# A change to a kernel

A Trainium2 kernel in raw Bass. Each change is traced through the code before it is run; then its result is given, and at the end why.

## The inputs

From the reference program:

~~~python
kernel_name = 'mk_flamingo_gated_d1_seqx_r4_d77ec5'
~~~

The reference program's inputs, by name, type and shape:

~~~text
x: float32 [4, 512, 512]
itok_BxS_13_99985: int32 [4, 512]
ctx_2048: float32 [4, 512, 512]
g_xattn: float32 [1]
g_ffn: float32 [1]
L0_ffn_w_gate: float32 [2048, 512]
L0_ffn_w_up: float32 [2048, 512]
L0_ffn_w_down: float32 [512, 2048]
~~~

## The kernel

This version passes the check below. Parts that the changes do not touch are left out, as marked.

~~~python
from contextlib import ExitStack
import concourse.bass as bass
from concourse import mybir
F32 = mybir.dt.float32
F32R = mybir.dt.float32r
BF16 = mybir.dt.bfloat16
I32 = mybir.dt.int32
ALU = mybir.AluOpType
ACT = mybir.ActivationFunctionType
AX_X = mybir.AxisListType.X
P = 128
T = 2048
D = 512
F = 2048
E = 4
NT = T // P
DC = D // P
FC = F // P
NQ = F // 512
VOCAB = 25000
PER_EXPERT = VOCAB // E
NI = NT + E - 1
N_LEAD = NT - 3
LN_EPS = 1e-5
Q_EPS = 1e-5
QB = 128.0
MAGIC = 12582912.0
HAD_SCALE = float(F) ** -0.5
C_ID, C_H, C_TRI, C_ONE, C_IOTA = 0, P, 2 * P, 3 * P, 4 * P
C_TOK, C_ROW = 5 * P, 5 * P + NT
C_PART, C_N = 5 * P + 2 * NT, 5 * P + 2 * NT + 4
def ds(i, n=1):
    return bass.ds(i, n)
class Steps:
    def __init__(self, eng, sem, base=0):
        self.eng, self.sem, self.base, self.n = eng, sem, base, 0
    def did(self, ins):
        ins.then_inc(self.sem, 1)
        self.n += 1
        return self.n
    def wait(self, number=None):
        self.eng.wait_ge(self.sem, self.base + (self.n if number is None else number))
def gated_moe_bitnet_kernel(nc, x, ids, ctxt, wgate, wup, wdown, gates, consts, out):
    with ExitStack() as persistent:
        def sb(name, shape, dt, stack=persistent):
            return stack.enter_context(nc.sbuf_tensor(name, shape, dt))
        def sem(name):
            return persistent.enter_context(nc.semaphore(name))
# ... lines 49 to 91 left out
        xn = scratch[:, 0:2, :]
        sil = scratch[:, 2, :]
        act = scratch[:, 3, :]
        xT_hi = sb("xT_hi", [P, D], F32R, early)
        xT_lo = sb("xT_lo", [P, D], F32R, early)
        aT_hi = sb("aT_hi", [P, D], F32R, early)
        aT_lo = sb("aT_lo", [P, D], F32R, early)
        idt = sb("idt", [P, NT], I32, early)
        member = sb("member", [P, E, NT], F32, early)
        total = sb("total", [P, E * NT], F32, early)
        incl = sb("incl", [P, E * NT], F32, early)
        excl = sb("excl", [P, E * NT], F32, early)
        place = sb("place", [P, E, NT], F32, early)
        pos = sb("pos", [P, NT], F32, early)
        pos_i = sb("pos_i", [P, NT], I32, early)
        hi_i = sb("hi_i", [P, NT], I32, early)
        lo_i = sb("lo_i", [P, NT], I32, early)
        hi_f = sb("hi_f", [P, NT], F32, early)
        lo_f = sb("lo_f", [P, NT], BF16, early)
        iota_bf = sb("iota_bf", [P, P], BF16, early)
        pick_part = sb("pick_part", [P, NT, 2, NT], BF16, early)
        order_part = sb("order_part", [P, 2, NT], F32, early)
        start = sb("start", [P, E + 1], F32, early)
        start_i = sb("start_i", [P, E], I32, early)
        cut_i = sb("cut_i", [P, E], I32, early)
        cut = sb("cut", [P, E], F32, early)
        cut_row = sb("cut_row", [P, E], F32, early)
        cut_place = sb("cut_place", [P, E], F32, early)
        tile_e = sb("tile_e", [P, NT], F32, early)
        place_e = sb("place_e", [P, NT], F32, early)
        base_mask = sb("base_mask", [P, NT], F32, early)
        cut_mask = sb("cut_mask", [P, 3, 4], F32, early)
        weight = sb("weight", [P, NI], F32, early)
        tile_tab = sb("tile_tab", [P, NI], I32, early)
        exp_tab = sb("exp_tab", [P, NI], I32, early)
        early.close()
        late = ExitStack()
        xqT = sb("xqT", [P, 2, DC, P], BF16, late)
        sg = sb("sg", [P, 2, 512], F32, late)
        prod = sb("prod", [P, 2, FC, P], F32, late)
        bfly = sb("bfly", [P, FC, P], F32, late)
        mixed = sb("mixed", [P, 2, FC, P], F32, late)
        mT = sb("mT", [P, 2, 4, P], F32, late)
        y = sb("y", [P, 2, F], F32, late)
        yq = sb("yq", [P, 2, F], BF16, late)
        yqT = sb("yqT", [P, 2, 4, P], BF16, late)
        ymax_part = sb("ymax_part", [P, 2, 3], F32, late)
        ymax = sb("ymax", [P, 2], F32, late)
        yamax = sb("yamax", [P, 2], F32, late)
        yrec = sb("yrec", [P, 2], F32, late)
        yqs = sb("yqs", [P, 2], F32, late)
        yqs_minus = sb("yqs_minus", [P, 2], F32, late)
        out_s = sb("out_s", [P, NT], F32, late)
        res = sb("res", [P, 2, D], F32, late)
        late.close()
        bank = [persistent.enter_context(nc.psum_tensor(f"bank{b}", [P, 512], F32)) for b in range(8)]
        ps_xT, ps_h, ps_aT, ps_y, ps_rank, ps_order, ps_wsum = (bank[b] for b in (0, 1, 2, 3, 4, 5, 6))
        ps_y_last = bank[4]
        ps_gate, ps_up, ps_mT, ps_had, ps_yT, ps_down, ps_xqT = bank[0], (bank[1], bank[2]), *bank[3:8]
        yT_bf, xqT_bf = (b_[:, 0:D // 2].bitcast(BF16).rearrange("p (b m) -> p b m", m=P) for b_ in (ps_yT, ps_xqT))
        end_mT, end_had, end_yT, end_down = (ps_mT, ps_gate), (ps_had, ps_up[0]), (yT_bf, xqT_bf), (ps_down, ps_up[1])
        in_ids, in_small = sem("in_ids"), sem("in_small")
        in_slot = [sem(f"in_slot{c}") for c in range(4)]
        gathered = [sem(f"gathered{t}") for t in range(7)]
        dve_step, pool_step, act_step = sem("dve_step"), sem("pool_step"), sem("act_step")
        member_set, rank_done, picks_set, order_done, order_set = map(
            sem, ("member_set", "rank_done", "picks_set", "order_done", "order_set"))
        tables_set, tanh_done, id_bf_set = sem("tables_set"), sem("tanh_done"), sem("id_bf_set")
        ct_hi_set, ct_lo_set = sem("ct_hi_set"), sem("ct_lo_set")
        stats_set, rstd_set, xn_set = sem("stats_set"), sem("rstd_set"), sem("xn_set")
        xT_done, xT_hi_set, xT_lo_set = sem("xT_done"), sem("xT_hi_set"), sem("xT_lo_set")
        h_done, sil_set, act_set = sem("h_done"), sem("sil_set"), sem("act_set")
        aT_done, aT_hi_set, aT_lo_set = sem("aT_done"), sem("aT_hi_set"), sem("aT_lo_set")
        y_done, item_done = sem("y_done"), sem("item_done")
        wabs_set, wsum_done = sem("wabs_set"), sem("wsum_done")
        wclip_set, wq_set = sem("wclip_set"), sem("wq_set")
        fstats_set, frstd_set, xq_set = sem("fstats_set"), sem("frstd_set"), sem("xq_set")
        xamax_set, factors_set, xn2_set, xqs_set, xround_set = map(
            sem, ("xamax_set", "factors_set", "xn2_set", "xqs_set", "xround_set"))
        factor_c_set = sem("factor_c_set")
        pick_tile_set, row_picks_set = sem("pick_tile_set"), sem("row_picks_set")
        top_set, xrec_set, yamax_set, yrec_set = map(sem, ("top_set", "xrec_set", "yamax_set", "yrec_set"))
        xqT_done, xqT_set = sem("xqT_done"), sem("xqT_set")
        gate_done, up_done, sg_set, prod_set = sem("gate_done"), sem("up_done"), sem("sg_set"), sem("prod_set")
        mixed_set, mT_done, mT_set = sem("mixed_set"), sem("mT_done"), sem("mT_set")
        had_done, y_set = sem("had_done"), sem("y_set")
        yqs_set, yround_set, yq_set, yq_end_set = map(
            sem, ("yqs_set", "yround_set", "yq_set", "yq_end_set"))
        yT_done, yqT_set, down_done, res_set = sem("yT_done"), sem("yqT_set"), sem("down_done"), sem("res_set")
        stored = [sem("stored0"), sem("stored1")]
        res_free = sem("res_free")
        block = persistent.enter_context(nc.Block())
        W_DRAM = (wgate, wup, wdown)
        @block.sync
        def _(sp):
            sp.dma_start(idt[:, :], ids).then_inc(in_ids, 16)
            sp.dma_start(cst[:, :], consts).then_inc(in_small, 16)
            sp.dma_start(gate_in[:, :], gates).then_inc(in_small, 16)
            for e in range(E):
                sp.dma_start(stage[:, e, :], ctxt[:, e, :]).then_inc(in_slot[e], 16)
            for w in range(3):
                for c in range(4):
                    if w == 0:
                        sp.wait_ge(ct_lo_set, c + 1)
                    else:
                        sp.wait_ge(wq_set, 4 * (w - 1) + c + 1)
                    sp.dma_start(stage[:, c, :], W_DRAM[w][:, c, :]).then_inc(in_slot[c], 16)
        @block.gpsimd
        def _(pool):
            nc.gpsimd.memset(neg_half[:, :], -0.5).then_inc(pool_step, 1)
            nc.gpsimd.nop().then_inc(res_free, 1)
            nc.gpsimd.nop().then_inc(res_free, 1)
            pool.wait_ge(order_set, 1)
            n = 1
            def gather(t):
                pool.indirect_dma_start(out=xs[:, t, :], out_offset=None, in_=x,
                                        in_offset=bass.IndirectOffsetOnAxis(ap=order[:, t:t + 1], axis=0),
                                        bounds_check=T - 1).then_inc(gathered[min(t, 6)], 16)
            def item_scale(k, n):
                b = k % 2
                pool.wait_ge(stats_set, k + 1)
                nc.gpsimd.tensor_scalar(item_var[:, b:b + 1], item_mv[:, b, 1:2], 1.0, LN_EPS, ALU.mult,
                                        ALU.add).then_inc(pool_step, 1)
                pool.wait_ge(pool_step, n + 1)
                nc.gpsimd.tensor_tensor(item_rstd[:, b:b + 1], item_var[:, b:b + 1], neg_half[:, :],
                                        ALU.pow).then_inc(rstd_set, 1)
                return n + 1
            for t in range(4):
                gather(t)
            n = item_scale(0, n)
            gather(4)
# ... lines 223 to 228 left out
            for k in range(3, NI):
                n = item_scale(k, n)
            def ffn_scale(t, n):
                b = t % 2
                pool.wait_ge(fstats_set, t + 1)
                nc.gpsimd.tensor_scalar(ffn_var[:, b:b + 1], ffn_mv[:, b, 1:2], 1.0, LN_EPS, ALU.mult,
                                        ALU.add).then_inc(pool_step, 1)
                pool.wait_ge(pool_step, n + 1)
                nc.gpsimd.tensor_tensor(ffn_rstd[:, b:b + 1], ffn_var[:, b:b + 1], neg_half[:, :],
                                        ALU.pow).then_inc(pool_step, 1)
                pool.wait_ge(pool_step, n + 2)
                nc.gpsimd.tensor_scalar(ffn_shift[:, b:b + 1], ffn_mv[:, b, 0:1], ffn_rstd[:, b:b + 1], -1.0,
                                        ALU.mult, ALU.mult).then_inc(frstd_set, 1)
                return n + 2
            def x_int_scale(t):
                b = t % 2
                pool.wait_ge(xrec_set, t + 1)
                nc.gpsimd.tensor_scalar(xqs[:, b:b + 1], xrec[:, b:b + 1], QB, 1.0, ALU.mult,
                                        ALU.mult).then_inc(xqs_set, 1)
            def y_int_scale(t):
                b = t % 2
                pool.wait_ge(yamax_set, t + 1)
                nc.gpsimd.tensor_scalar(out_s[:, t:t + 1], yamax[:, b:b + 1], down_c[:, :], 1.0, ALU.mult, ALU.mult)
                pool.wait_ge(yrec_set, t + 1)
                nc.gpsimd.tensor_scalar(yqs[:, b:b + 1], yrec[:, b:b + 1], up_s[:, t:t + 1], QB, ALU.mult,
                                        ALU.mult).then_inc(yqs_set, 1)
            def ffn_factors(t):
                b = t % 2
                pool.wait_ge(xamax_set, t + 1)
                if t >= 2:
                    pool.wait_ge(sg_set, NQ * (t - 1))
                nc.gpsimd.tensor_scalar(gate_s[:, b:b + 1], xamax[:, b:b + 1], gate_c[:, :], 1.0, ALU.mult, ALU.mult)
                nc.gpsimd.tensor_scalar(up_s[:, t:t + 1], xamax[:, b:b + 1], up_c[:, :], 1.0, ALU.mult,
                                        ALU.mult).then_inc(factors_set, 1)
            n = ffn_scale(0, n)
            n = ffn_scale(1, n)
            x_int_scale(0)
            pool.wait_ge(factor_c_set, 1)
            ffn_factors(0)
            for t in range(NT + 4):
                if 3 <= t <= NT:
                    y_int_scale(t - 3)
                if t + 1 < NT:
                    ffn_factors(t + 1)
                    x_int_scale(t + 1)
                if t >= 4:
                    r = t - 4
                    pool.wait_ge(res_set, r + 1)
                    pool.indirect_dma_start(out=out, in_=res[:, r % 2, :], in_offset=None,
                                            out_offset=bass.IndirectOffsetOnAxis(ap=order[:, r:r + 1], axis=0),
                                            bounds_check=T - 1).then_inc(stored[r % 2], 16)
                    if r >= 1:
                        pool.wait_ge(stored[(r - 1) % 2], 16 * ((r - 1) // 2 + 1))
                        pool.nop().then_inc(res_free, 1)
                if t + 2 < NT:
                    n = ffn_scale(t + 2, n)
            pool.wait_ge(stored[0], 16 * (NT // 2))
            pool.wait_ge(stored[1], 16 * (NT // 2))
        @block.tensor
        def _(pe):
            def f32_transposes(bank_, src, done):
                for c in range(4):
                    last = nc.tensor.transpose(bank_[:, c * P:(c + 1) * P], src(c), ident)
                last.then_inc(done, 1)
            pe.wait_ge(in_small, 32)
            pe.wait_ge(member_set, 1)
            m = member[:, :, :].rearrange("p e t -> p (e t)")
            nc.tensor.matmul(ps_rank[:, 0:64], cst[:, C_TRI:C_TRI + P], m, start=True, stop=True)
            nc.tensor.matmul(ps_order[:, 64:128], cst[:, C_ONE:C_ONE + P], m, start=True,
                             stop=True).then_inc(rank_done, 1)
            pe.wait_ge(picks_set, 1)
            pe.wait_ge(row_picks_set, 1)
            for t in range(NT):
                last = nc.tensor.matmul(ps_wsum[:, 0:2 * NT], pick_row[:, t, :],
                                        pick_part[:, t, :, :].rearrange("p a t -> p (a t)"),
                                        start=(t == 0), stop=(t == NT - 1))
            last.then_inc(order_done, 1)
            def expert_of(k):
                return pe.value_load(exp_tab[0:1, ds(k)], min_val=0, max_val=E - 1)
            def product(bank_, lhs_hi, lhs_lo, e, done):
                last = None
                for c in range(DC):
                    cols = slice(c * P, (c + 1) * P)
                    for n, (l, r) in enumerate(((lhs_hi, ct_hi), (lhs_hi, ct_lo), (lhs_lo, ct_hi))):
                        last = nc.tensor.matmul(bank_[:, :], l[:, cols], r[:, ds(e * DC + c), :],
                                                start=(c == 0 and n == 0), stop=(c == DC - 1 and n == 2))
                last.then_inc(done, 1)
            def x_transposes(k, b):
                pe.wait_ge(xn_set, k + 1)
                f32_transposes(ps_xT, lambda c: xn[:, b, c * P:(c + 1) * P], xT_done)
            def up_product(k, b, first=False):
                e = expert_of(k)
                pe.wait_ge(ct_hi_set, e + 1)
                pe.wait_ge(ct_lo_set, e + 1)
                pe.wait_ge(xT_hi_set, k + 1)
                pe.wait_ge(xT_lo_set, k + 1)
                if not first:
                    pe.wait_ge(act_set, k)
                product(ps_h, xT_hi[:, :], xT_lo[:, :], e, h_done)
            def a_transposes(k):
                pe.wait_ge(act_set, k + 1)
                f32_transposes(ps_aT, lambda c: act[:, c * P:(c + 1) * P], aT_done)
            def down_product(k, bank_=ps_y):
                e = expert_of(k)
                pe.wait_ge(aT_hi_set, k + 1)
                pe.wait_ge(aT_lo_set, k + 1)
                product(bank_, aT_hi[:, :], aT_lo[:, :], e, y_done)
# ... lines 336 to 340 left out
            def round_(w, last=False):
                for i in range(6):
                    k = w * 6 + (i + 1)
                    up_product(k, (i + 1) % 2)
                    if i == 2:
                        pe.wait_ge(wabs_set, w * 4 + 4)
                        nc.tensor.matmul(ps_wsum[:, 0:4], cst[:, C_ONE:C_ONE + P],
                                         wabs[:, :], start=True, stop=True).then_inc(wsum_done, 1)
                    if not (last and i == 5):
                        x_transposes(k + 1, i % 2)
                    down_product(k - 1)
                    a_transposes(k)
            with pe.Fori(0, 2) as w:
                round_(w)
            round_(2, last=True)
            def x_int_transposes(t, b):
                pe.wait_ge(xq_set, t + 1)
                for c in range(DC):
                    last = nc.tensor.transpose(xqT_bf[:, c, :], xq[:, b, c * P:(c + 1) * P], ident_bf[:, :])
                last.then_inc(xqT_done, 1)
            def gate_up(t, b, n):
                if n == 0:
                    pe.wait_ge(xqT_set, t + 1)
                q = t * NQ + n
                if not (isinstance(q, int) and q == 0):
                    pe.wait_ge(sg_set, q)
                for c in range(DC):
                    last = nc.tensor.matmul(ps_gate[:, :], xqT[:, b, c, :],
                                            wq[:, 0, c * F + 512 * n:c * F + 512 * (n + 1)],
                                            start=(c == 0), stop=(c == DC - 1))
                last.then_inc(gate_done, 1)
                if not (isinstance(q, int) and q < 2):
                    pe.wait_ge(prod_set, q - 1)
                for c in range(DC):
                    last = nc.tensor.matmul(ps_up[n % 2][:, :], xqT[:, b, c, :],
                                            wq[:, 1, c * F + 512 * n:c * F + 512 * (n + 1)],
                                            start=(c == 0), stop=(c == DC - 1))
                last.then_inc(up_done, 1)
            def mix_transposes(t, b, n, bank_):
                if n % 2 == 0:
                    pe.wait_ge(mixed_set, t * 2 + (n // 2 + 1))
                f32_transposes(bank_, lambda c: mixed[:, b, 4 * n + c, :], mT_done)
            def hadamard(t, n, bank_):
                pe.wait_ge(mT_set, t * NQ + n + 1)
                for c in range(4):
                    last = nc.tensor.matmul(bank_[:, c * P:(c + 1) * P], mT[:, n % 2, c, :], had, start=True, stop=True)
                last.then_inc(had_done, 1)
            def y_transposes(t, b, m, bank_, end=False):
                if end:
                    pe.wait_ge(yq_end_set, (t - (NT - 2)) * NQ + (m + 1))
                else:
                    pe.wait_ge(yq_set, t * NQ + (m + 1))
                for g in range(4):
                    block_ = m * 4 + g
                    last = nc.tensor.transpose(bank_[:, g, :], yq[:, b, block_ * P:(block_ + 1) * P], ident_bf[:, :])
                last.then_inc(yT_done, 1)
            def down_product_int(t, m, bank_):
                pe.wait_ge(yqT_set, t * NQ + (m + 1))
                for g in range(4):
                    block_ = m * 4 + g
                    last = nc.tensor.matmul(bank_[:, :], yqT[:, m % 2, g, :], wq[:, 2, block_ * D:(block_ + 1) * D],
                                            start=(m == 0 and g == 0), stop=(m == 3 and g == 3))
                last.then_inc(down_done, 1)
            def body(t, b, gu=True, had_=True, down=True, down_last=True, xt=True):
                for n in range(NQ):
                    y_quarter, t_down, b_down = (down, t - 3, 1 - b) if n >= 2 else (down_last, t - 4, b)
                    m = (n - 2) % NQ
                    if had_:
                        mix_transposes(t - 2, b, n, ps_mT)
                    if y_quarter:
                        y_transposes(t_down, b_down, m, yT_bf)
                    if gu:
                        if isinstance(t, int) and t == 0 and n == 1:
                            pe.wait_ge(aT_lo_set, NI)
                        gate_up(t, b, n)
                    if xt and n == 3:
                        x_int_transposes(t + 1, 1 - b)
                    if had_:
                        q = (t - 2) * NQ + n
                        if not (isinstance(q, int) and q == 0):
# ... lines 421 to 426 left out
            def tail():
                A, B, C = NT - 3, NT - 2, NT - 1
# ... lines 429 to 464 left out
            for t in range(NT - 2, NT + 1):
                body(t, t % 2, gu=t < NT, xt=t < NT - 1)
            tail()
        @block.scalar
        def _(act_e):
# ... lines 470 to 480 left out
            def x_upper(k, b):
                act_e.wait_ge(xT_done, k + 1)
                nc.scalar.activation(xT_hi[:, :], ps_xT[:, :], ACT.Copy).then_inc(xT_hi_set, 1)
            def silu_h(k):
                act_e.wait_ge(h_done, k + 1)
                nc.scalar.activation(sil, ps_h[:, :], ACT.Silu).then_inc(sil_set, 1)
            def a_upper(k):
                act_e.wait_ge(aT_done, k + 1)
                nc.scalar.activation(aT_hi[:, :], ps_aT[:, :], ACT.Copy).then_inc(aT_hi_set, 1)
            def weight_abs(w, c):
                act_e.wait_ge(in_slot[c], w * 16 + 32)
                nc.scalar.activation(wq[:, 2, c * F:(c + 1) * F], stage[:, c, :], ACT.Abs,
                                     accum_out=wabs[:, c:c + 1]).then_inc(wabs_set, 1)
            def weight_round(w, c):
                act_e.wait_ge(wclip_set, w * 4 + (c + 1))
                act_e.wait_ge(ct_hi_set, E)
                nc.scalar.activation(wq[:, ds(w), c * F:(c + 1) * F].rearrange("p a n -> p (a n)"),
                                     stage[:, c, :], ACT.Copy, bias=-MAGIC).then_inc(wq_set, 1)
# ... lines 499 to 502 left out
            def ln_normalise(t, b):
                act_e.wait_ge(frstd_set, t + 1)
                act_e.wait_ge(ct_hi_set, E)
                nc.scalar.activation(xn2[:, b, :], xs[:, ds(t), :].rearrange("p a n -> p (a n)"), ACT.Identity,
                                     scale=ffn_rstd[:, b:b + 1], bias=ffn_shift[:, b:b + 1]).then_inc(xn2_set, 1)
            def ln_round(t, b):
                act_e.wait_ge(xqs_set, t + 1)
                nc.scalar.activation(xn2[:, b, :], xn2[:, b, :], ACT.Copy, bias=MAGIC,
                                     scale=xqs[:, b:b + 1]).then_inc(xround_set, 1)
            def x_int_evacuate(t, b):
                act_e.wait_ge(xqT_done, t + 1)
                nc.scalar.activation(xqT[:, b, :, :], xqT_bf[:, :, :], ACT.Copy).then_inc(xqT_set, 1)
# ... lines 515 to 537 left out
            def y_round(b, m):
                quarter = y[:, b, 512 * m:512 * (m + 1)]
                nc.scalar.activation(quarter, quarter, ACT.Copy, bias=MAGIC,
                                     scale=yqs[:, b:b + 1]).then_inc(yround_set, 1)
            def mT_evacuate(t, n, bank_):
                q = t * NQ + n
                act_e.wait_ge(mT_done, q + 1)
                if not (isinstance(q, int) and q < 2):
                    act_e.wait_ge(had_done, q - 1)
                nc.scalar.activation(mT[:, n % 2, :, :].rearrange("p c m -> p (c m)"), bank_[:, :],
                                     ACT.Copy).then_inc(mT_set, 1)
            def yqT_evacuate(t, m, bank_):
                q = t * NQ + m
                act_e.wait_ge(yT_done, q + 1)
                if not (isinstance(q, int) and q < 2):
                    act_e.wait_ge(down_done, q - 1)
                nc.scalar.activation(yqT[:, m % 2, :, :], bank_[:, :, :], ACT.Copy, scale=-1.0,
                                     bias=QB - 1).then_inc(yqT_set, 1)
            def y_evacuate(t, b, n, bank_):
                act_e.wait_ge(had_done, t * NQ + n + 1)
                nc.scalar.activation(y[:, b, 512 * n:512 * (n + 1)], bank_[:, :], ACT.Copy).then_inc(y_set, 1)
            def y_cut(t, b, m):
                act_e.wait_ge(yround_set, t * NQ + m + 1)
                nc.scalar.activation(yq[:, b, 512 * m:512 * (m + 1)], y[:, b, 512 * m:512 * (m + 1)], ACT.Relu,
                                     scale=-1.0, bias=relu_top[:, :]).then_inc(yq_set, 1)
            def body(t, b, gu=True, had_=True, rnd=True, rnd_last=True, down=True, down_last=True, xt=True):
                for n in range(NQ):
                    rounding, t_rnd, b_rnd = (rnd, t - 3, 1 - b) if n >= 1 else (rnd_last, t - 4, b)
                    m = (n - 1) % NQ
                    if had_:
                        mT_evacuate(t - 2, n, ps_mT)
                    if down if n >= 2 else down_last:
                        yqT_evacuate(t - 3 if n >= 2 else t - 4, (n - 2) % NQ, yT_bf)
                    if rounding and n != 1:
                        y_round(b_rnd, m)
                    if gu:
                        q = t * NQ + n
                        act_e.wait_ge(gate_done, q + 1)
                        if not (isinstance(q, int) and q < 2):
                            act_e.wait_ge(prod_set, q - 1)
                        if n == 0:
                            act_e.wait_ge(factors_set, t + 1)
                        nc.scalar.activation(sg[:, n % 2, :], ps_gate[:, :], ACT.Silu,
                                             scale=gate_s[:, b:b + 1]).then_inc(sg_set, 1)
                    if rounding and n == 1:
# ... lines 583 to 594 left out
            def tail():
                A, B, C = NT - 3, NT - 2, NT - 1
# ... lines 597 to 608 left out
                for t in (B, C):
                    for m in range(1 if t == B else 0, NQ):
                        yqT_evacuate(t, m, end_yT[m % 2])
            act_e.wait_ge(top_set, 1)
# ... lines 613 to 618 left out
            for t in range(NT - 2, NT + 1):
                body(t, t % 2, gu=t < NT, xt=t < NT - 1)
            tail()
        @block.vector
        def _(dve):
            tt, ts, stt = nc.vector.tensor_tensor, nc.vector.tensor_scalar, nc.vector.scalar_tensor_tensor
            st = Steps(dve, dve_step)
            nc.vector.memset(relu_top[:, :], MAGIC + QB - 1).then_inc(top_set, 1)
# ... lines 627 to 630 left out
            st.wait()
            st.did(ts(member[:, 0, :], member[:, 1, :], -1.0, 1.0, ALU.mult, ALU.add))
            for e in range(1, E - 1):
                last = tt(member[:, e, :], member[:, e, :], member[:, e + 1, :], ALU.subtract)
            last.then_inc(member_set, 1)
            def ct_lower(e):
                dve.wait_ge(ct_hi_set, e + 1)
                hi = ct_hi[:, e * DC:(e + 1) * DC, :].rearrange("p c n -> p (c n)")
                lo = ct_lo[:, e * DC:(e + 1) * DC, :].rearrange("p c n -> p (c n)")
                tt(lo, stage[:, e, :], hi.bitcast(F32), ALU.subtract).then_inc(ct_lo_set, 1)
            dve.wait_ge(in_small, 32)
            nc.vector.tensor_copy(ident_bf[:, :], ident).then_inc(id_bf_set, 1)
# ... lines 643 to 645 left out
            st.wait()
            st.did(nc.vector.tensor_tensor_scan(excl[:, :], incl[:, :], total[:, :], 0.0, ALU.mult, ALU.add))
            st.wait()
            st.did(tt(excl[:, :], excl[:, :], total[:, :], ALU.subtract))
            st.wait()
            pl = place[:, :, :].rearrange("p e t -> p (e t)")
            st.did(tt(pl, ps_rank[:, 0:64], excl[:, :], ALU.add))
            st.wait()
            st.did(tt(pl, pl, member[:, :, :].rearrange("p e t -> p (e t)"), ALU.mult))
            st.wait()
            st.did(nc.vector.tensor_reduce(pos[:, :], place[:, :, :].rearrange("p e t -> p t e"), AX_X, ALU.add))
            st.wait()
            st.did(nc.vector.tensor_copy(pos_i[:, :], pos[:, :]))
# ... lines 659 to 664 left out
            st.wait()
            tt(pick_tile[:, :, :], cst[:, C_IOTA:C_IOTA + NT].unsqueeze(1).to_broadcast([P, NT, NT]),
               hi_f[:, :].unsqueeze(2).to_broadcast([P, NT, NT]), ALU.is_equal).then_inc(pick_tile_set, 1)
            st.did(tt(pick_row, iota_bf[:, :].unsqueeze(1).to_broadcast([P, NT, P]),
                      lo_f[:, :].unsqueeze(2).to_broadcast([P, NT, P]), ALU.is_equal))
            dve.wait_ge(pick_tile_set, 1)
            tt(pick_part[:, :, 0, :], pick_tile[:, :, :],
               cst[:, C_IOTA:C_IOTA + NT].unsqueeze(2).to_broadcast([P, NT, NT]), ALU.mult).then_inc(picks_set, 1)
            dve.wait_ge(order_done, 1)
            st.did(nc.vector.tensor_copy(order_part[:, :, :].rearrange("p a t -> p (a t)"), ps_wsum[:, 0:2 * NT]))
            st.wait()
            stt(order[:, :], order_part[:, 0, :], float(P), order_part[:, 1, :], ALU.mult,
                ALU.add).then_inc(order_set, 1)
            ct_lower(0)
            row0 = cst[:, C_ROW:C_ROW + NT]
# ... lines 680 to 689 left out
            for e in range(2, E):
                st.wait()
                st.did(stt(tile_e[:, :], row0, start[:, e:e + 1], tile_e[:, :], ALU.is_ge, ALU.add))
                st.did(stt(place_e[:, :], places, start[:, e:e + 1], place_e[:, :], ALU.is_ge, ALU.add))
            st.wait()
            st.did(tt(base_mask[:, :], place_e[:, :], tile_e[:, :], ALU.is_equal))
            st.did(ts(cut[:, :], cut_i[:, :], float(NT - 1), None, ALU.min))
            st.wait()
            st.did(ts(cut_row[:, :], cut[:, :], float(P), None, ALU.mult))
            st.wait()
            st.did(ts(cut_place[:, :], cut_row[:, :], part, None, ALU.add))
            st.wait()
            st.did(tt(cut_mask[:, :, 0], cut_place[:, 1:E], start[:, 1:E], ALU.is_ge))
            st.did(tt(cut_mask[:, :, 1], cut_place[:, 1:E], start[:, 2:E + 1], ALU.is_lt))
            st.did(tt(cut_mask[:, :, 2], cut_row[:, 1:E], start[:, 1:E], ALU.not_equal))
            st.wait()
            st.did(tt(cut_mask[:, :, 3], cut_mask[:, :, 0], cut_mask[:, :, 1], ALU.mult))
            st.wait()
            st.did(tt(cut_mask[:, :, 3], cut_mask[:, :, 3], cut_mask[:, :, 2], ALU.mult))
            st.wait()
            dve.wait_ge(tanh_done, 1)
            g = tanh_g[:, 0:1]
            L, X = N_LEAD, N_LEAD + E - 1
# ... lines 713 to 723 left out
            def tile_of(k):
                if isinstance(k, int) and k < N_LEAD:
                    return k
                return dve.value_load(tile_tab[0:1, ds(k)], min_val=0, max_val=NT - 1)
            def rows(tau):
                return xs[:, ds(tau), :].rearrange("p a n -> p (a n)")
            def stats(k, b, s, tau=None):
                tau = tile_of(k) if tau is None else tau
                s.did(nc.vector.bn_stats(item_stats[:, b, :], rows(tau)))
                s.wait()
                nc.vector.memset(spacer[:, :], 0.0)
                nc.vector.bn_aggr(item_mv[:, b, :], item_stats[:, b, :]).then_inc(stats_set, 1)
            def normalise(k, b, tau=None):
                tau = tile_of(k) if tau is None else tau
                dve.wait_ge(rstd_set, k + 1)
                dve.wait_ge(stats_set, k + 1)
                ts(xn[:, b, :], rows(tau), item_mv[:, b, 0:1], item_rstd[:, b:b + 1], ALU.subtract,
                   ALU.mult).then_inc(xn_set, 1)
            def x_lower(k, b):
                dve.wait_ge(xT_hi_set, k + 1)
                tt(xT_lo[:, :], ps_xT[:, :], xT_hi[:, :].bitcast(F32), ALU.subtract).then_inc(xT_lo_set, 1)
            def act_mul(k):
                dve.wait_ge(sil_set, k + 1)
                tt(act, ps_h[:, :], sil, ALU.mult).then_inc(act_set, 1)
            def a_lower(k):
                dve.wait_ge(aT_hi_set, k + 1)
                tt(aT_lo[:, :], ps_aT[:, :], aT_hi[:, :].bitcast(F32), ALU.subtract).then_inc(aT_lo_set, 1)
            def update(k, bank_=ps_y, tau=None):
                tau = tile_of(k) if tau is None else tau
                dve.wait_ge(y_done, k + 1)
                stt(rows(tau), bank_[:, :], weight[:, ds(k)], rows(tau), ALU.mult, ALU.add).then_inc(item_done, 1)
            dve.wait_ge(gathered[0], 16)
            stats(0, 0, st)
# ... lines 757 to 770 left out
            def ln_stats(t, b, s):
                s.did(nc.vector.bn_stats(ffn_stats[:, b, :], rows(t)))
            def ln_aggregate(t, b, s):
                s.wait()
                nc.vector.memset(spacer[:, :], 0.0)
                nc.vector.bn_aggr(ffn_mv[:, b, :], ffn_stats[:, b, :]).then_inc(fstats_set, 1)
            def ln_max(t, b, s):
                dve.wait_ge(xn2_set, t + 1)
                return s.did(nc.vector.tensor_reduce(xmax[:, b:b + 1], xn2[:, b, :], AX_X, ALU.max,
                                                     apply_absolute_value=True))
            def ln_clip(b, s, max_step):
                s.wait(max_step)
                ts(xamax[:, b:b + 1], xmax[:, b:b + 1], Q_EPS, None, ALU.max).then_inc(xamax_set, 1)
            def ln_reciprocal(t, b):
                dve.wait_ge(xamax_set, t + 1)
                nc.vector.reciprocal(xrec[:, b:b + 1], xamax[:, b:b + 1]).then_inc(xrec_set, 1)
            def ln_quantise(t, b):
                dve.wait_ge(xround_set, t + 1)
                ts(xq[:, b, :], xn2[:, b, :], MAGIC, QB - 1, ALU.subtract, ALU.min).then_inc(xq_set, 1)
            def round_(w, s, last=False):
                for i in range(6):
# ... lines 792 to 797 left out
                    def clip_above(c):
                        return s.did(ts(stage[:, c, :], stage[:, c, :], wscale[:, ds(w)], 1.0, ALU.mult, ALU.min))
                    if i >= 3:
                        clip_step = clip_above(c)
                    act_mul(k)
                    if last and i == 5:
                        ln_quantise(0, 0)
                    else:
                        x_lower(k + 1, 1 - b)
                    if i == 2:
                        dve.wait_ge(wsum_done, w + 1)
                        s.did(nc.vector.tensor_reduce(wsum[:, ds(w)], ps_wsum[:, 0:4], AX_X, ALU.add))
                        s.wait()
                        s.did(ts(wmean[:, ds(w)], wsum[:, ds(w)], 1.0 / (D * F), Q_EPS, ALU.mult, ALU.max))
# ... lines 812 to 827 left out
                    if i >= 2:
                        s.wait(clip_step)
                        ts(stage[:, c, :], stage[:, c, :], -1.0, MAGIC, ALU.max, ALU.add).then_inc(wclip_set, 1)
                    if not (last and i >= 4):
                        normalise(k + 2, b, tau_next)
                    if last and i == 5:
                        a_lower(k)
                    update(k - 1, tau=tau_update)
                    if not (last and i == 5):
                        a_lower(k)
                    if last and i == 4:
                        step = ln_max(0, 0, s)
                        ln_clip(0, s, step)
                        ln_reciprocal(0, 0)
                    if last and i == 3:
                        s.did(ts(gate_c[:, :], wmean[:, 0:1], 1.0 / QB, None, ALU.mult))
                        s.did(ts(up_c[:, :], wmean[:, 1:2], HAD_SCALE / QB, None, ALU.mult))
                        ts(down_c[:, :], wmean[:, 2:3], tanh_g[:, 1:2], 1.0 / QB, ALU.mult,
                           ALU.mult).then_inc(factor_c_set, 1)
                dve.wait_ge(item_done, w * 6 + 6)
            base, per = st.n, 6 + 3 + 4
            with dve.Fori(0, 2) as w:
                s = Steps(dve, dve_step, w * per + base)
                round_(w, s)
                assert s.n == per
            st.n += 2 * per
            round_(2, st, last=True)
            dve.wait_ge(wq_set, 12)
            def y_max(t, b, part, quarters, s):
                first, end = quarters
                dve.wait_ge(y_set, t * NQ + end)
                return s.did(nc.vector.tensor_reduce(ymax_part[:, b, part:part + 1], y[:, b, 512 * first:512 * end],
                                                     AX_X, ALU.max, apply_absolute_value=True))
            def y_max_all(b, s, part_step, parts=2):
                s.wait(part_step)
                return s.did(nc.vector.tensor_reduce(ymax[:, b:b + 1], ymax_part[:, b, 0:parts], AX_X, ALU.max))
            def y_clip(t, b, s, max_step):
                dve.wait_ge(factors_set, t + 1)
                s.wait(max_step)
                ts(yamax[:, b:b + 1], ymax[:, b:b + 1], up_s[:, ds(t)], Q_EPS, ALU.mult, ALU.max).then_inc(yamax_set, 1)
            def y_reciprocal(t, b):
                dve.wait_ge(yamax_set, t + 1)
                nc.vector.reciprocal(yrec[:, b:b + 1], yamax[:, b:b + 1]).then_inc(yrec_set, 1)
            def multiply(t, b, n):
                dve.wait_ge(sg_set, t * NQ + (n + 1))
                dve.wait_ge(up_done, t * NQ + (n + 1))
                tt(prod[:, b, 4 * n:4 * n + 4, :].rearrange("p c m -> p (c m)"), ps_up[n % 2][:, :],
                   sg[:, n % 2, :], ALU.mult).then_inc(prod_set, 1)
            def butterfly(b, n, half):
                src = (prod[:, b, :, :], bfly[:, :, :], prod[:, b, :, :], bfly[:, :, :])[n]
                dst = (bfly[:, :, :], prod[:, b, :, :], bfly[:, :, :], mixed[:, b, :, :])[n]
                src, dst = (a.rearrange("p (g two h) m -> p g two (h m)", two=2, h=2 ** n) for a in (src, dst))
                return tt(dst[:, :, half], src[:, :, 0], src[:, :, 1], ALU.subtract if half else ALU.add)
            def finish(t, b, bank_=ps_down):
                dve.wait_ge(down_done, t * NQ + NQ)
                dve.wait_ge(res_free, t + 1)
                stt(res[:, b, :], bank_[:, :], out_s[:, ds(t)], rows(t), ALU.mult, ALU.add).then_inc(res_set, 1)
            def body(t, b, s, gu=True, bf=True, ym=True, rnd=True, fin=True, ln=True, ln2=True):
                o = 1 - b
                for n in range(NQ):
                    if ln and n == 2:
                        ln_reciprocal(t + 1, o)
                    if rnd and n == 0 and gu:
                        y_step = y_max(t - 3, o, 1, (2, 4), s)
                    if bf:
                        if n == 0:
                            dve.wait_ge(prod_set, (t - 1) * NQ + NQ)
                        else:
                            s.wait(bfly_step)
                        if n == 3:
                            if not (isinstance(t, int) and t < 3):
                                dve.wait_ge(mT_done, (t - 3) * NQ + NQ)
                            butterfly(o, n, 0).then_inc(mixed_set, 1)
                        else:
                            s.did(butterfly(o, n, 0))
                    if rnd and n == 0 and not gu:
                        y_step = y_max(t - 3, o, 1, (2, 4), s)
                    if rnd and n == 1:
                        y_reciprocal(t - 3, o)
                    if ln and n == 3:
                        ln_quantise(t + 1, o)
                    if fin and n == 2:
                        finish(t - 4, b)
                    if bf:
                        if n == 3:
                            butterfly(o, n, 1).then_inc(mixed_set, 1)
                        else:
                            bfly_step = s.did(butterfly(o, n, 1))
                    if rnd and n == 0:
                        y_step = y_max_all(o, s, y_step)
                    if ln and n == 1:
                        max_step = ln_max(t + 1, o, s)
                    if ln2 and n == 3:
                        ln_stats(t + 2, b, s)
                    if ym and n == 2:
                        y_max(t - 2, b, 0, (0, 2), s)
                    if gu:
                        late = isinstance(t, int) and t == 1
                        if late and n == 1:
                            update(NI - 1, ps_y_last)
                            multiply(t, b, 0)
                        if not (late and n == 0):
                            multiply(t, b, n)
                    if ln and n == 1:
                        ln_clip(o, s, max_step)
                    if ln2 and n == 3:
                        ln_aggregate(t + 2, b, s)
                    if rnd and n == 0:
                        y_clip(t - 3, o, s, y_step)
            def y_integers(t, b, m):
                quarter = y[:, b, 512 * m:512 * (m + 1)]
                st.did(ts(quarter, quarter, yqs_minus[:, b:b + 1], MAGIC, ALU.mult, ALU.add))
                st.wait()
                ts(yq[:, b, 512 * m:512 * (m + 1)], quarter, MAGIC - (QB - 1), 0.0, ALU.subtract,
                   ALU.max).then_inc(yq_end_set, 1)
            def tail():
                A, B, C = NT - 3, NT - 2, NT - 1
                for t in (B, C):
                    parts = ((0, 2), (2, 4)) if t == B else ((0, 2), (2, 3), (3, 4))
                    for part, quarters in enumerate(parts):
                        step = y_max(t, t % 2, part, quarters, st)
                    step = y_max_all(t % 2, st, step, len(parts))
                    y_clip(t, t % 2, st, step)
                    y_reciprocal(t, t % 2)
                    dve.wait_ge(yrec_set, t + 1)
                    b = t % 2
                    st.did(ts(yqs_minus[:, b:b + 1], yrec[:, b:b + 1], up_s[:, t:t + 1], -QB, ALU.mult, ALU.mult))
                    st.did(ts(out_s[:, t:t + 1], yamax[:, b:b + 1], down_c[:, :], None, ALU.mult))
                    st.wait()
                    for m in range(NQ):
                        y_integers(t, t % 2, m)
                    if t == B:
                        finish(A, A % 2, end_down[0])
                finish(B, B % 2, end_down[0])
                finish(C, C % 2, end_down[1])
            def flags(t):
                return dict(gu=t < NT, bf=1 <= t <= NT, ym=2 <= t < NT, rnd=3 <= t, fin=4 <= t,
                            ln=t < NT - 1, ln2=t < NT - 2)
            for t in range(4):
                before = st.n
                body(t, t % 2, st, **flags(t))
                if t == 1:
                    dve.wait_ge(item_done, NI)
            base, per = st.n, st.n - before
            with dve.Fori(2, NT // 2 - 1) as pair:
                for b in range(2):
                    t = pair * 2
# ... lines 975 to 981 left out
def constants():
# ... lines 983 to 994 left out
    c[:, C_PART] = np.arange(P)
    return c
def kernel(x, itok_BxS_13_99985, ctx_2048, g_xattn, g_ffn, L0_ffn_w_gate, L0_ffn_w_up, L0_ffn_w_down):
    import numpy as np
    import concourse.bacc as bacc
    from concourse.bass_utils import run_bass_kernel_spmd
    def rows_in_chunks(a, parts):
        return a.reshape(parts, P, -1).transpose(1, 0, 2)
    x = np.asarray(x)
    shape = x.shape
    ctx_t = np.asarray(ctx_2048).transpose(0, 2, 1)
    arrays = {
# ... lines 1007 to 1010 left out
        "wup_dram": rows_in_chunks(np.asarray(L0_ffn_w_up).T, DC),
        "wdown_dram": rows_in_chunks(np.asarray(L0_ffn_w_down).T, FC).reshape(P, 4, 4 * D),
        "gates_dram": np.tile(np.concatenate([np.asarray(g_xattn), np.asarray(g_ffn)]), (P, 1)),
        "consts_dram": constants(),
# ... lines 1015 to 1017 left out
    aps = [nc.dram_tensor(n, a.shape, mybir.dt.from_np(a.dtype), kind="ExternalInput").ap()
           for n, a in arrays.items()]
    out = nc.dram_tensor("out_dram", (T, D), F32, kind="ExternalOutput").ap()
    gated_moe_bitnet_kernel(nc, *aps, out)
    r = run_bass_kernel_spmd(nc, [arrays], core_ids=[0])
    return r.results[0]["out_dram"].reshape(shape)
~~~

## The check

Each version is built for the chip and then run in the instruction-level simulator with its race detector on. The run must end, and the outputs must be finite and agree with the reference within bounds. A version can fail by a data race, a semaphore race, a deadlock, NaN or inf, wrong values, a read of memory that it has not written, or a refusal by the build. The simulator fills memory that was never written with NaN and refuses most reads of bytes that still belong to an earlier tile.

## Change 1, to the kernel above

~~~diff
--- before.py
+++ after.py
@@ -128,7 +128,7 @@
         late = ExitStack()
         xqT = sb("xqT", [P, 2, DC, P], BF16, late)
         sg = sb("sg", [P, 2, 512], F32, late)
-        prod = sb("prod", [P, 2, FC, P], F32, late)
+        wide = sb("wide", [P, 2, 3, FC // 2, P], F32, late)
         bfly = sb("bfly", [P, FC, P], F32, late)
         mixed = sb("mixed", [P, 2, FC, P], F32, late)
         mT = sb("mT", [P, 2, 4, P], F32, late)
@@ -180,6 +180,7 @@
         yT_done, yqT_set, down_done, res_set = sem("yT_done"), sem("yqT_set"), sem("down_done"), sem("res_set")
         stored = [sem("stored0"), sem("stored1")]
         res_free = sem("res_free")
+        diff_set, sum_done = sem("diff_set"), sem("sum_done")
         block = persistent.enter_context(nc.Block())
         W_DRAM = (wgate, wup, wdown)
         @block.sync
@@ -265,7 +266,13 @@
             x_int_scale(0)
             pool.wait_ge(factor_c_set, 1)
             ffn_factors(0)
+            def half_sum(t):
+                b = t % 2
+                pool.wait_ge(diff_set, t + 1)
+                pool.dma_start(wide[:, b, 0, :, :], wide[:, b, 1, :, :], accum_op=ALU.add).then_inc(sum_done, 16)
             for t in range(NT + 4):
+                if 1 <= t <= NT:
+                    half_sum(t - 1)
                 if 3 <= t <= NT:
                     y_int_scale(t - 3)
                 if t + 1 < NT:
@@ -377,8 +384,8 @@
                                             start=(c == 0), stop=(c == DC - 1))
                 last.then_inc(up_done, 1)
             def mix_transposes(t, b, n, bank_):
-                if n % 2 == 0:
-                    pe.wait_ge(mixed_set, t * 2 + (n // 2 + 1))
+                if n < 2:
+                    pe.wait_ge(mixed_set, t * 2 + (n + 1))
                 f32_transposes(bank_, lambda c: mixed[:, b, 4 * n + c, :], mT_done)
             def hadamard(t, n, bank_):
                 pe.wait_ge(mT_set, t * NQ + n + 1)
@@ -871,13 +878,18 @@
             def multiply(t, b, n):
                 dve.wait_ge(sg_set, t * NQ + (n + 1))
                 dve.wait_ge(up_done, t * NQ + (n + 1))
-                tt(prod[:, b, 4 * n:4 * n + 4, :].rearrange("p c m -> p (c m)"), ps_up[n % 2][:, :],
-                   sg[:, n % 2, :], ALU.mult).then_inc(prod_set, 1)
+                tt(wide[:, b, n // 2, 4 * (n % 2):4 * (n % 2) + 4, :].rearrange("p c m -> p (c m)"),
+                   ps_up[n % 2][:, :], sg[:, n % 2, :], ALU.mult).then_inc(prod_set, 1)
+            def half_difference(t, b):
+                dve.wait_ge(prod_set, t * NQ + NQ)
+                tt(wide[:, b, 2, :, :], wide[:, b, 0, :, :], wide[:, b, 1, :, :], ALU.subtract).then_inc(diff_set, 1)
             def butterfly(b, n, half):
-                src = (prod[:, b, :, :], bfly[:, :, :], prod[:, b, :, :], bfly[:, :, :])[n]
-                dst = (bfly[:, :, :], prod[:, b, :, :], bfly[:, :, :], mixed[:, b, :, :])[n]
-                src, dst = (a.rearrange("p (g two h) m -> p g two (h m)", two=2, h=2 ** n) for a in (src, dst))
-                return tt(dst[:, :, half], src[:, :, 0], src[:, :, 1], ALU.subtract if half else ALU.add)
+                halves = wide[:, b, 0:3:2, :, :]
+                flat = bfly[:, :, :].rearrange("p (a c) m -> p a c m", a=2)
+                last = mixed[:, b, :, :].rearrange("p (a c) m -> p a c m", a=2)
+                src, dst = ((halves, flat), (flat, halves), (halves, last))[n - 1]
+                src, dst = (a.rearrange("p a (g two h) m -> p a g two (h m)", two=2, h=2 ** (n - 1)) for a in (src, dst))
+                return tt(dst[:, :, :, half], src[:, :, :, 0], src[:, :, :, 1], ALU.subtract if half else ALU.add)
             def finish(t, b, bank_=ps_down):
                 dve.wait_ge(down_done, t * NQ + NQ)
                 dve.wait_ge(res_free, t + 1)
@@ -889,9 +901,9 @@
                         ln_reciprocal(t + 1, o)
                     if rnd and n == 0 and gu:
                         y_step = y_max(t - 3, o, 1, (2, 4), s)
-                    if bf:
-                        if n == 0:
-                            dve.wait_ge(prod_set, (t - 1) * NQ + NQ)
+                    if bf and n >= 1:
+                        if n == 1:
+                            dve.wait_ge(sum_done, t * 16)
                         else:
                             s.wait(bfly_step)
                         if n == 3:
@@ -908,7 +920,7 @@
                         ln_quantise(t + 1, o)
                     if fin and n == 2:
                         finish(t - 4, b)
-                    if bf:
+                    if bf and n >= 1:
                         if n == 3:
                             butterfly(o, n, 1).then_inc(mixed_set, 1)
                         else:
@@ -932,6 +944,8 @@
                         ln_clip(o, s, max_step)
                     if ln2 and n == 3:
                         ln_aggregate(t + 2, b, s)
+                    if gu and n == 3:
+                        half_difference(t, b)
                     if rnd and n == 0:
                         y_clip(t - 3, o, s, y_step)
             def y_integers(t, b, m):
~~~

### Trace

1. Hunks in order.
   - `prod` [P,2,FC,P] becomes `wide` [P,2,3,8,P] F32 in the `late` stack.
   - Semaphores `diff_set` and `sum_done` are new.
   - Pool gains `half_sum(t)`, an accumulating DMA of slot 1 onto slot 0 of `wide[:, b]`, called first in trips 1..NT.
   - `mix_transposes` waits at n = 0 and 1 instead of 0 and 2.
   - `multiply` writes `wide[:, b, n // 2, ...]`; `half_difference` writes slot 2; `butterfly` works over slots 0 and 2.
   - In the DVE `body`, stage n = 0 goes, n = 1 waits on `sum_done`, and `half_difference` runs at n = 3.

2. Is the transform the same? The old stages paired blocks at distances 1, 2, 4, 8. The new first stage pairs c with c+8: `multiply` for n=0,1 fills slot 0 blocks 0..7, and n=2,3 fills slot 1, i.e. c = 8..15. The DMA makes slot 0 the sum and DVE makes slot 2 the difference, `wide[:, b, 0, :, :], wide[:, b, 1, :, :], ALU.subtract`, which has the old sign. Then n = 1, 2, 3 use h = 1, 2, 4 inside each half. These stages act on different index bits and commute. The last stage writes `mixed` with a=0 as blocks 0..7 and a=1 as 8..15, the old order. Values agree up to fp32 rounding order.

3. Operand shapes. `halves` is [P, 2 (step 2048 elements), 8, 128]. After the rearrange and the `half` index it is [P, a, g, h·m]: (2,4,128) for n=1, (2,2,256) for n=2, (2,1,512) for n=3. `flat` and `last` give the same counts. That is three free dims beside the partition; the Trainium skill gives the tensor-tensor layout as three 3-D patterns, with the channel count carried apart. All are SBUF fp32 starting at partition 0, so no quadrant mismatch. Legal.

4. Accumulating DMA: legal where it is issued? `pool.dma_start(..., accum_op=ALU.add)` is on the GpSimd queue, and the Trainium skill's DMA page allows per-element accumulate on that path only. Source and destination are each 8×128 contiguous fp32 (4096 bytes) on 128 partitions, same dtype, and no destination element is named twice. The page also warns that a write by anyone else between its read and its write is lost. So who touches slot 0 in that window?

5. Take item 0, b=0. DVE body 0 does four multiplies (prod_set = 4). At n=3 `half_difference(0, 0)` waits `prod_set` 4, reads slots 0 and 1, writes slot 2 and increments `diff_set` to 1. Pool trip 1 waits 1 and starts the DMA, so the difference has finished reading slot 0 before it is changed. DVE body 1 writes `wide[:, 1]` through `multiply(1, ...)`, the other buffer. At n=1 it waits `sum_done` ≥ 1*16 and only then runs `butterfly(0, 1, 0)`. Buffer 0 is next written by `butterfly` n=2, behind that wait, and by `multiply(2, 0)` in body 2. The window is closed to other writers.

6. Slot 2 RAW: `butterfly` n=1 reads what `half_difference` wrote one body earlier. There is no direct wait, but `sum_done` follows from `diff_set`, so it is ordered through Pool. n=2 and n=3 wait `bfly_step`, set by the second half of the preceding stage. Stage 3 now reads `wide` rather than `bfly`, and the next body's `multiply` overwrites slot 0. Both are on DVE, and between them `half_difference` waits for `prod_set` t * NQ + NQ, which counts the `multiply` issued behind the last butterfly reads. The skill's overlap hazard concerns one instruction's own operands. No fault follows.

7. Can `sum_done` be met by mixed increments? `half_sum(t)` needs `diff_set` t+1, which DVE gives at body t n=3, after its wait for `sum_done` ≥ 16t at n=1 of that body. So DMA t starts only after all 16 of DMA t-1. Middle trip t=8: wait 128, DMAs 0..7 complete, DMA 8 not startable. Last, t=16: wait 256, DMA 15. One in flight at a time, hence each count is exact.

8. Pool order and deadlock. Trip 1 opens with `half_sum(0)`, needing DVE body 0 n=3. Trip 0 before it needs `xamax_set` 2 (body 0 n=1), then `fstats_set` 3 from `ln_aggregate` at body 0 n=3, printed before `half_difference`. Nothing in trip 0 needs body 1. Middle, t=8: trip 7 ends on `res_set` 4 (body 7 n=2), an older store and `fstats_set` 10 (body 7 n=3); then `half_sum(7)` waits `diff_set` 8, body 7 n=3. DVE body 8 n=0 needs `factors_set` 6, long given. At n=1 it needs `sum_done` 128, which the first operation of trip 8 supplies, ahead of `y_int_scale(5)`. At t=16 `half_sum(15)` comes from body 15, the last with `gu`, and body 16 has `bf`. No cycle.

9. PE waits. First half of n=3 (h=4, half 0) writes `mixed` blocks 0..3 and 8..11; the second writes 4..7 and 12..15. `mix_transposes` n=0 reads 0..3 after 2t+1, n=1 reads 4..7 after 2t+2, and n=2, 3 follow on PE behind both. The old waits would have let n=1 through early; the changed line covers that. The overwrite of `mixed` keeps `dve.wait_ge(mT_done, (t - 3) * NQ + NQ)`.

10. Step counts: two `did` calls vanish per body, but `base, per = st.n, st.n - before` is computed from body 3, which has the loop's flags. `bfly_step` is first assigned at n=1 and first used at n=2.

11. Space and overlay. `late` grows by 2·8·128·4 = 8192 bytes, to about 88 KiB, and lies over `early`, whose first allocations are in lines 49 to 91, left out; the peak cannot be formed. Everything after `wide` shifts by 8 KiB. The early names still live in body 0 and 1 are those of item 18: `weight`, `tile_tab`, aT and ct, until `update(NI - 1, ps_y_last)` at body 1 n=1. `bfly` is first written at body 1 n=1, just before that update, and slot 2 at body 0 n=3. Whether either now falls on bytes PE still reads depends on the unseen layout and on the unseen place of `down_product(18)`. `mixed`, and `mT` and `y` behind it, come after the update. This stays open but is not shown to fail.

12. Never-written reads: slots 0 and 1 by `multiply`, slot 2 by `half_difference`, `bfly` halves 0 and 1 at n=1, `mixed` both halves at n=3, all before their first reads. No printed line still names `prod`.

13. Weighing. The riskiest new access is the DMA's read-modify-write of slot 0; `pool.wait_ge(diff_set, t + 1)` closes its start and `dve.wait_ge(sum_done, t * 16)` its end. The remaining doubt is the shifted overlay and total space. The forecast is that it passes.

Verdict before the run: it passes the check (chance of passing: 75 in 100).

### Result

The version passed the check. It also gave the right result on a Trainium2 chip.

## Why change 1 passed

A near version failed with a data race:

~~~text
RaceCondition: Single-core race (core 0)
READ(mixed) without proper synchronization with prior op WRITE(mixed) which is DVE instruction #281, but this READ is only synchronized with DVE instructions through #280.
Prior Instruction I-5285 : DVE TensorTensor out=[dt.float32@mixed_set+512:[[4096, 128], [1024, 2], [1, 512]]] in=[dt.float32@wide_set:[[6144, 128], [2048, 2], [1, 512]], dt.float32@wide_set+512:[[6144, 128], [2048, 2], [1, 512]]] op=AluOpType.subtract  update:S[mixed_set]++1
[cut]
~~~

From that version to this one:

~~~diff
--- before.py
+++ after.py
@@ -385,6 +385,6 @@
                 last.then_inc(up_done, 1)
             def mix_transposes(t, b, n, bank_):
-                if n % 2 == 0:
-                    pe.wait_ge(mixed_set, t * 2 + (n // 2 + 1))
+                if n < 2:
+                    pe.wait_ge(mixed_set, t * 2 + (n + 1))
                 f32_transposes(bank_, lambda c: mixed[:, b, 4 * n + c, :], mT_done)
             def hadamard(t, n, bank_):
~~~

The change reshapes the last butterfly stage. In the kernel before the change that stage paired blocks 8 apart: its first half wrote blocks 0..7 of `mixed` and its second 8..15, so a wait at n = 0 and n = 2 covered all four transposes. Now each half writes inside both 8-block groups: the first gives 0..3 and 8..11, the second 4..7 and 12..15. `mix_transposes` at n = 1 reads blocks 4..7, so it needs both increments. The line `if n < 2:` with `pe.wait_ge(mixed_set, t * 2 + (n + 1))` gives 2t + 1 at n = 0 and 2t + 2 at n = 1; n = 2 and 3 follow on PE.

The near version kept `if n % 2 == 0:`. Its message names the write: `mixed_set+512`, two runs of 512 with step 1024, which is blocks 4..7 and 12..15, the second half. The read is ordered only through #280, one short of #281; likely it is the n = 1 transposes, which the message does not name.

The rule, from code and message: a cross-engine read needs a wait, at it or earlier on its engine, that covers the write of its own blocks. Another new hazard, the accumulating DMA on slot 0, is bounded for item t by `diff_set` t + 1 and, in DVE body t + 1, `sum_done` 16(t + 1).

The trace in hindsight. Step 9 decided it: it listed the blocks of each half and found that the old waits "would have let n=1 through early", which the near run confirms.

Step 10 is false in "body 3, which has the loop's flags": `fin=4<=t` is False at t = 3 and True from t = 4, where the loop starts. The count holds because `finish` makes no `did` call.

Step 13 ranks the DMA as riskiest; the accesses it bounds are rightly closed in steps 5 and 7. Step 11 rested on left-out lines (49 to 91 and part of PE's body), and its list of live early names omits `exp_tab`, which `down_product` reads through `expert_of`. The pass settles that the space fits and, for the simulator on these inputs, that the shifted overlay met no reported conflict; the chip run gave the right result.

To carry over. When a change alters which blocks each half of a producer's last stage writes, list the blocks per semaphore increment and recheck each consumer's wait against the blocks that it reads.
